# PSUM placement in the first phase's rank and node-statistics set-up, and the wait before its weight matmuls

A Trainium2 kernel in raw Bass, reviewed for correctness before it was run.

## The reference

~~~python
import numpy as np
import jax
import jax.numpy as jnp
def _softmax(x, axis=-1):
    return jax.nn.softmax(x, axis=axis)
def _gelu(x):
    return jax.nn.gelu(x, approximate=True)
def _silu(x):
    return jax.nn.silu(x)
def _sigmoid(x):
    return jax.nn.sigmoid(x)
def _layernorm(x, axis=-1, eps=1e-05):
    m = jnp.mean(x, axis=axis, keepdims=True)
    v = jnp.var(x, axis=axis, keepdims=True)
    return (x - m) / jnp.sqrt(v + eps)
def _scatter_add(tgt, idx, src, axis=0):
    return tgt.at[idx].add(src)
def _segment_sum(src, seg, n):
    return jax.ops.segment_sum(src, seg, n)
kernel_name = 'mk_gnn_resnorm_d4_gnn_r8_596971'
def setup_inputs(seed: int=0):
    np.random.seed(seed)
    _w = jnp.asarray
    def _rec_inputs():
        import jax
        import jax.numpy as jnp
        _gk = jax.random.key(seed)
        x = -0.000202 + 1 * jax.random.normal(jax.random.fold_in(_gk, 1), (6250, 128), jnp.float32)
        _s = jax.random.randint(jax.random.fold_in(_gk, 2), (50000,), 0, 6250, jnp.int32)
        _d = jax.random.randint(jax.random.fold_in(_gk, 3), (50000,), 0, 6250, jnp.int32)
        _loop = jnp.arange(6250, dtype=jnp.int32)
        src = jnp.concatenate([_s, _d, _loop])
        dst = jnp.concatenate([_d, _s, _loop])
        _o = jnp.argsort(dst, stable=True)
        src = src[_o]
        dst = dst[_o]
        edge_weight = jax.random.uniform(jax.random.fold_in(_gk, 13), (106250,), jnp.float32, 0.0, 1)
        return (x, src, dst, edge_weight)
    x, src, dst, edge_weight = _rec_inputs()
    def _L0_gnn_setup():
        import jax, jax.numpy as jnp
        import numpy as np
        N_NODES = 6250
        N_EDGES = 100000
        D_IN = 128
        D_OUT = 128
        key = jax.random.key(seed)
        k1, k2, k3 = jax.random.split(key, 3)
        x = jax.random.normal(k1, (N_NODES, D_IN), dtype=jnp.float32)
        edge_index = jax.random.randint(k2, (2, N_EDGES), 0, N_NODES, dtype=jnp.int64)
        weight = jax.random.normal(k3, (2 * D_IN, D_OUT), dtype=jnp.float32) * (6.0 / (2 * D_IN + D_OUT)) ** 0.5
        return {'x': x, 'edge_index': edge_index, 'weight': weight}
    _L0_gnn_all = _L0_gnn_setup()
    _L0_gnn_in = {k: v for k, v in _L0_gnn_all.items() if k in ('weight',)}
    del _L0_gnn_all
    def _L1_gnn_setup():
        import jax, jax.numpy as jnp
        import numpy as np
        N = 12500
        E = 100000
        D = 128
        key = jax.random.key(seed)
        ks = jax.random.split(key, 12)
        s = lambda fan_in: 1.0 / np.sqrt(fan_in)
        return {'h': jax.random.normal(ks[0], (N, D), dtype=jnp.float32), 'w': jax.random.uniform(ks[1], (E,), dtype=jnp.float32), 'src': jax.random.randint(ks[2], (E,), 0, N, dtype=jnp.int32), 'dst': jax.random.randint(ks[3], (E,), 0, N, dtype=jnp.int32), 'W1': jax.random.uniform(ks[4], (2 * D + 1, D), jnp.float32, -s(2 * D + 1), s(2 * D + 1)), 'b1': jnp.zeros((D,), jnp.float32), 'W2': jax.random.uniform(ks[5], (D, D), jnp.float32, -s(D), s(D)), 'b2': jnp.zeros((D,), jnp.float32), 'U1': jax.random.uniform(ks[6], (2 * D, D), jnp.float32, -s(2 * D), s(2 * D)), 'c1': jnp.zeros((D,), jnp.float32), 'U2': jax.random.uniform(ks[7], (D, D), jnp.float32, -s(D), s(D)), 'c2': jnp.zeros((D,), jnp.float32)}
    _L1_gnn_all = _L1_gnn_setup()
    _L1_gnn_in = {k: v for k, v in _L1_gnn_all.items() if k in ('W1', 'b1', 'W2', 'b2', 'U1', 'c1', 'U2', 'c2')}
    del _L1_gnn_all
    def _L2_gnn_setup():
        import jax, jax.numpy as jnp
        import numpy as np
        N_NODES = 6250
        N_EDGES = 100000
        IN_CH = 128
        OUT_CH = 128
        MLP_HID = 64
        key = jax.random.key(seed)
        ks = jax.random.split(key, 8)
        x = jax.random.normal(ks[0], (N_NODES, IN_CH), dtype=jnp.float32)
        edge_index = jax.random.randint(ks[1], (2, N_EDGES), 0, N_NODES, dtype=jnp.int64)
        s1 = 1.0 / np.sqrt(2 * IN_CH)
        mlp_w1 = jax.random.uniform(ks[2], (2 * IN_CH, MLP_HID), jnp.float32, -s1, s1)
        mlp_b1 = jax.random.uniform(ks[3], (MLP_HID,), jnp.float32, -s1, s1)
        s2 = 1.0 / np.sqrt(MLP_HID)
        mlp_w2 = jax.random.uniform(ks[4], (MLP_HID, 1), jnp.float32, -s2, s2)
        mlp_b2 = jax.random.uniform(ks[5], (1,), jnp.float32, -s2, s2)
        s3 = 1.0 / np.sqrt(IN_CH)
        conv_w = jax.random.uniform(ks[6], (IN_CH, OUT_CH), jnp.float32, -s3, s3)
        conv_b = jnp.zeros((OUT_CH,), jnp.float32)
        return {'x': x, 'edge_index': edge_index, 'mlp_w1': mlp_w1, 'mlp_b1': mlp_b1, 'mlp_w2': mlp_w2, 'mlp_b2': mlp_b2, 'conv_w': conv_w, 'conv_b': conv_b}
    _L2_gnn_all = _L2_gnn_setup()
    _L2_gnn_in = {k: v for k, v in _L2_gnn_all.items() if k in ('mlp_w1', 'mlp_b1', 'mlp_w2', 'mlp_b2', 'conv_w', 'conv_b')}
    del _L2_gnn_all
    def _L3_gnn_setup():
        import jax, jax.numpy as jnp
        import numpy as np
        N = 6250
        E = 100000
        IN_DIM = 128
        HEADS = 4
        OUT_C = 32
        HC = HEADS * OUT_C
        key = jax.random.key(seed)
        ks = jax.random.split(key, 12)
        x = jax.random.normal(ks[0], (N, IN_DIM), dtype=jnp.float32)
        edge_index = jax.random.randint(ks[1], (2, E), 0, N, dtype=jnp.int64)
        s = 1.0 / np.sqrt(IN_DIM)
        Wq = jax.random.normal(ks[2], (IN_DIM, HC), dtype=jnp.float32) * s
        bq = jnp.zeros((HC,), dtype=jnp.float32)
        Wk = jax.random.normal(ks[3], (IN_DIM, HC), dtype=jnp.float32) * s
        bk = jnp.zeros((HC,), dtype=jnp.float32)
        Wv = jax.random.normal(ks[4], (IN_DIM, HC), dtype=jnp.float32) * s
        bv = jnp.zeros((HC,), dtype=jnp.float32)
        Wskip = jax.random.normal(ks[5], (IN_DIM, HC), dtype=jnp.float32) * s
        bskip = jnp.zeros((HC,), dtype=jnp.float32)
        Wbeta = jax.random.normal(ks[6], (3 * HC, 1), dtype=jnp.float32) * (1.0 / np.sqrt(3 * HC))
        return {'x': x, 'edge_index': edge_index, 'Wq': Wq, 'bq': bq, 'Wk': Wk, 'bk': bk, 'Wv': Wv, 'bv': bv, 'Wskip': Wskip, 'bskip': bskip, 'Wbeta': Wbeta}
    _L3_gnn_all = _L3_gnn_setup()
    _L3_gnn_in = {k: v for k, v in _L3_gnn_all.items() if k in ('Wq', 'bq', 'Wk', 'bk', 'Wv', 'bv', 'Wskip', 'bskip', 'Wbeta')}
    del _L3_gnn_all
    return {'x': x, 'src': src, 'dst': dst, 'edge_weight': edge_weight, 'L0_gnn_weight': _L0_gnn_in['weight'], 'L1_gnn_W1': _L1_gnn_in['W1'], 'L1_gnn_b1': _L1_gnn_in['b1'], 'L1_gnn_W2': _L1_gnn_in['W2'], 'L1_gnn_b2': _L1_gnn_in['b2'], 'L1_gnn_U1': _L1_gnn_in['U1'], 'L1_gnn_c1': _L1_gnn_in['c1'], 'L1_gnn_U2': _L1_gnn_in['U2'], 'L1_gnn_c2': _L1_gnn_in['c2'], 'L2_gnn_mlp_w1': _L2_gnn_in['mlp_w1'], 'L2_gnn_mlp_b1': _L2_gnn_in['mlp_b1'], 'L2_gnn_mlp_w2': _L2_gnn_in['mlp_w2'], 'L2_gnn_mlp_b2': _L2_gnn_in['mlp_b2'], 'L2_gnn_conv_w': _L2_gnn_in['conv_w'], 'L2_gnn_conv_b': _L2_gnn_in['conv_b'], 'L3_gnn_Wq': _L3_gnn_in['Wq'], 'L3_gnn_bq': _L3_gnn_in['bq'], 'L3_gnn_Wk': _L3_gnn_in['Wk'], 'L3_gnn_bk': _L3_gnn_in['bk'], 'L3_gnn_Wv': _L3_gnn_in['Wv'], 'L3_gnn_bv': _L3_gnn_in['bv'], 'L3_gnn_Wskip': _L3_gnn_in['Wskip'], 'L3_gnn_bskip': _L3_gnn_in['bskip'], 'L3_gnn_Wbeta': _L3_gnn_in['Wbeta']}
def reference(x, src, dst, edge_weight, L0_gnn_weight, L1_gnn_W1, L1_gnn_b1, L1_gnn_W2, L1_gnn_b2, L1_gnn_U1, L1_gnn_c1, L1_gnn_U2, L1_gnn_c2, L2_gnn_mlp_w1, L2_gnn_mlp_b1, L2_gnn_mlp_w2, L2_gnn_mlp_b2, L2_gnn_conv_w, L2_gnn_conv_b, L3_gnn_Wq, L3_gnn_bq, L3_gnn_Wk, L3_gnn_bk, L3_gnn_Wv, L3_gnn_bv, L3_gnn_Wskip, L3_gnn_bskip, L3_gnn_Wbeta):
    import jax
    import jax.numpy as jnp
    def _L0_gnn_ref(x, edge_index, weight):
        import jax, jax.numpy as jnp
        import numpy as np
        N_NODES = 6250
        N_EDGES = 100000
        D_IN = 128
        D_OUT = 128
        src = edge_index[0]
        dst = edge_index[1]
        n = x.shape[0]
        msgs = x[src]
        agg_sum = jax.ops.segment_sum(msgs, dst, num_segments=n)
        counts = jax.ops.segment_sum(jnp.ones((src.shape[0],), dtype=x.dtype), dst, num_segments=n)
        agg_mean = agg_sum / jnp.maximum(counts, 1.0)[:, None]
        h = jnp.concatenate([x, agg_mean], axis=-1)
        return h @ weight
    def _L1_gnn_ref(h, w, src, dst, W1, b1, W2, b2, U1, c1, U2, c2):
        import jax, jax.numpy as jnp
        import numpy as np
        N = 12500
        E = 100000
        D = 128
        n = h.shape[0]
        msg_in = jnp.concatenate([h[src], h[dst], w[:, None]], axis=1)
        msg = jax.nn.relu(msg_in @ W1 + b1) @ W2 + b2
        agg = jax.ops.segment_max(msg, dst, num_segments=n)
        deg = jax.ops.segment_sum(jnp.ones((dst.shape[0],), jnp.int32), dst, num_segments=n)
        agg = jnp.where((deg > 0)[:, None], agg, jnp.zeros((), h.dtype))
        upd_in = jnp.concatenate([h, agg], axis=1)
        return jax.nn.relu(upd_in @ U1 + c1) @ U2 + c2
    def _L2_gnn_ref(x, edge_index, mlp_w1, mlp_b1, mlp_w2, mlp_b2, conv_w, conv_b):
        import jax, jax.numpy as jnp
        import numpy as np
        N_NODES = 6250
        N_EDGES = 100000
        IN_CH = 128
        OUT_CH = 128
        MLP_HID = 64
        n = x.shape[0]
        row, col = (edge_index[0], edge_index[1])
        edge_feat = jnp.concatenate([x[row], x[col]], axis=-1)
        h = jax.nn.gelu(edge_feat @ mlp_w1 + mlp_b1, approximate=False)
        edge_weight = jax.nn.sigmoid(h @ mlp_w2 + mlp_b2)[:, 0]
        loop = jnp.arange(n, dtype=row.dtype)
        row_f = jnp.concatenate([row, loop])
        col_f = jnp.concatenate([col, loop])
        ew_f = jnp.concatenate([edge_weight, jnp.ones((n,), x.dtype)])
        deg = jax.ops.segment_sum(ew_f, col_f, num_segments=n)
        dinv = jnp.where(deg > 0, jax.lax.rsqrt(deg), 0.0)
        norm = dinv[row_f] * ew_f * dinv[col_f]
        xt = x @ conv_w
        msg = xt[row_f] * norm[:, None]
        out = jax.ops.segment_sum(msg, col_f, num_segments=n)
        return out + conv_b
    def _L3_gnn_ref(x, edge_index, Wq, bq, Wk, bk, Wv, bv, Wskip, bskip, Wbeta):
        import jax, jax.numpy as jnp
        import numpy as np
        N = 6250
        E = 100000
        IN_DIM = 128
        HEADS = 4
        OUT_C = 32
        HC = HEADS * OUT_C
        n = x.shape[0]
        src = edge_index[0]
        dst = edge_index[1]
        q = (x @ Wq + bq).reshape(n, HEADS, OUT_C)
        k = (x @ Wk + bk).reshape(n, HEADS, OUT_C)
        v = (x @ Wv + bv).reshape(n, HEADS, OUT_C)
        score = jnp.einsum('ehc,ehc->eh', q[dst], k[src]) / jnp.sqrt(jnp.asarray(OUT_C, dtype=x.dtype))
        m = jax.ops.segment_max(score, dst, num_segments=n)
        m = jnp.where(jnp.isfinite(m), m, 0.0)
        p = jnp.exp(score - m[dst])
        denom = jax.ops.segment_sum(p, dst, num_segments=n)
        alpha = p / jnp.maximum(denom[dst], 1e-16)
        msg = v[src] * alpha[:, :, None]
        out = jax.ops.segment_sum(msg, dst, num_segments=n)
        out = out.reshape(n, HC)
        x_r = x @ Wskip + bskip
        beta = jax.nn.sigmoid(jnp.concatenate([out, x_r, out - x_r], axis=-1) @ Wbeta)
        return beta * x_r + (1.0 - beta) * out
    edge_index = jnp.stack([src, dst])
    x = _layernorm(x + _L0_gnn_ref(x, edge_index, L0_gnn_weight), axis=-1)
    x = _layernorm(x + _L1_gnn_ref(x, edge_weight, src, dst, L1_gnn_W1, L1_gnn_b1, L1_gnn_W2, L1_gnn_b2, L1_gnn_U1, L1_gnn_c1, L1_gnn_U2, L1_gnn_c2), axis=-1)
    x = _layernorm(x + _L2_gnn_ref(x, edge_index, L2_gnn_mlp_w1, L2_gnn_mlp_b1, L2_gnn_mlp_w2, L2_gnn_mlp_b2, L2_gnn_conv_w, L2_gnn_conv_b), axis=-1)
    x = _layernorm(x + _L3_gnn_ref(x, edge_index, L3_gnn_Wq, L3_gnn_bq, L3_gnn_Wk, L3_gnn_bk, L3_gnn_Wv, L3_gnn_bv, L3_gnn_Wskip, L3_gnn_bskip, L3_gnn_Wbeta), axis=-1)
    return x
_drawn_inputs = setup_inputs
def setup_inputs(seed=0):
    import zlib
    import numpy as np
    out = dict(_drawn_inputs(seed))
    spreads = {'L1_gnn_b1': (0.0, 0.8),
     'L1_gnn_b2': (0.0, 0.36),
     'L1_gnn_c1': (0.0, 0.1),
     'L1_gnn_c2': (0.0, 0.1),
     'L2_gnn_conv_b': (0.0, 0.1),
     'L3_gnn_bq': (0.0, 0.705),
     'L3_gnn_bk': (0.0, 2.0),
     'L3_gnn_bv': (0.0, 0.1),
     'L3_gnn_bskip': (0.0, 0.1)}
    factors = {'edge_weight': 200.0, 'L2_gnn_mlp_w1': 5.279, 'L2_gnn_mlp_b1': 8.0, 'L2_gnn_mlp_w2': 4.758}
    for name, (base, spread) in spreads.items():
        noise = np.random.default_rng([zlib.crc32(name.encode()), seed]).standard_normal(out[name].shape)
        drawn = base * np.exp(spread * noise) if base else spread * noise
        out[name] = jnp.asarray(drawn.astype(out[name].dtype))
    for name, factor in factors.items():
        out[name] = (out[name] * factor).astype(out[name].dtype)
    return out
~~~

## The kernel before

This version failed with a data race:

~~~text
PsumBankConflict: PSUM bank conflict (core 0): PE WRITE(L0_pR1) and the earlier DVE READ(L0_pR1) both use PSUM bank 3, partitions 0-31, and nothing orders them: the earlier instruction is DVE instruction #4 and engine PE is only synchronized with DVE instructions through #3. Two engines may not access one 2048-byte PSUM bank within the same 32-partition quadrant at the same time, reads included and whether or not their bytes overlap (here partitions 0-103 on DVE and 0-127 on PE): the bank is one single-ported RAM per partition and the hardware does not arbitrate. On trn2 the NEFF runs to completion and NRT reports TRAINIUM_NC_ERROR_TYPE_PSUM_COLLISION (NRT_EXEC_COMPLETED_WITH_ERR, code 1004), a colliding read can return corrupted data and a colliding Activation or DVE write is mostly dropped; measured for every pairing of a PE write, an Activation read or write and a DVE read or write in one block, clean across quadrants and across banks. Order the two with a semaphore wait, or put them on different banks. (neuron-cc's scheduler fences such pairs, in a pass concourse does not run; Tile serializes the accesses to each PSUM bank.)
Prior Instruction I-8903 : DVE TensorCopy wait:S[L0_rbefore]>=1 out=[dt.float32@L0_rbefore_set:[[1, 104], [1, 1]]] in=[dt.float32@L0_pR1_set+511:[[512, 104], [1, 1]]]  update:S[L0_rlink]++1
[cut]
~~~

Parts that the change does not touch are left out, as marked.

~~~python
from contextlib import ExitStack
import concourse.bass as bass
from concourse import mybir
F32 = mybir.dt.float32
I32 = mybir.dt.int32
BF16 = mybir.dt.bfloat16
U8 = mybir.dt.uint8
ALU = mybir.AluOpType
ACT = mybir.ActivationFunctionType
AX = mybir.AxisListType.X
P = 128
N, E, D = 6250, 106250, 128
HID = 64
HEADS, HEAD = 4, 32
BT = 4
BE = BT * P
SLOTS = 4
DEEP = 8
KEPT = 3
SET_UP = 32
TILES = -(-E // (P * BT * SLOTS)) * BT * SLOTS
BATCHES = TILES // BT
EP = TILES * P
GT = SLOTS * BT
GE = GT * P
GROUPS = TILES // GT
NT = -(-N // P)
NP = NT * P
NB = -(-NT // BT)
NSLOTS = 3
COMBS = 7
FAR = -3.0e38
EPS = 1e-5
W3 = D + HEADS
W2 = HID + D
LO = 7
HIGH = NP // P
RANK_ROWS = 104
RANK_TILES = TILES // RANK_ROWS
RANKS = NP + BE
# ... lines 41 to 72 left out
class Phase:
# ... lines 74 to 77 left out
    def sb(self, name, shape, dtype=F32):
        return self.ctx.enter_context(self.nc.sbuf_tensor(f"{self.name}_{name}", shape, dtype))
    def ps(self, name, shape=(P, BE), dtype=F32):
        return self.ctx.enter_context(self.nc.psum_tensor(f"{self.name}_{name}", list(shape), dtype))
    def sem(self, name):
        s = self.nc.alloc_semaphore(name=f"{self.name}_{name}")
# ... lines 84 to 107 left out
def build(nc, d, out):
    with ExitStack() as ctx:
        def sb(name, shape, dtype=F32):
            return ctx.enter_context(nc.sbuf_tensor(name, shape, dtype))
        def dram(name, shape, dtype=F32):
            return nc.dram_tensor(name, shape, dtype, kind="Internal").ap()
        g = {}
        g["ident"] = sb("ident", [P, P])
        g["ones"] = sb("ones", [1, P])
        g["src"] = sb("src", [P, TILES + SLOTS * BT], I32)
        g["x"] = sb("x", [P, NT, D])
        g["last"] = sb("last", [P, NT], I32)
        g["first"] = sb("first", [P, NT], I32)
        g["has"] = sb("has", [P, NT])
        g["mean"] = sb("mean", [P, NT])
        g["same_c"] = sb("same_c", [P, TILES], U8)
        g["dlow"], g["dhigh"] = sb("dlow", [P, TILES], BF16), sb("dhigh", [P, TILES], BF16)
# ... lines 125 to 128 left out
        g["follow"] = [sb("w_W1", [P, 2 * D]), sb("w_M1", [P, W2 + HID]), sb("w_Wkvq", [P, 3 * D])]
        g["skip_dot"] = sb("skip_dot", [P, NT])
        wide = {n: sb("b_" + n, [P, w]) for n, w in (("bskip", D), ("W1w", D), ("b2", D), ("c2", D), ("kvq", 3 * D), ("conv_b", D), ("beta", 3 * D), ("m2", 1))}
        g["c1"], g["b1"], g["m1"] = sb("c1", [P, 1]), sb("b1", [P, 1]), sb("m1", [HID, 1])
# ... lines 133 to 150 left out
        g["head_of"] = sb("head_of", [P, -(-TILES // P)], I32)
        g["last3"] = sb("last3", [P, NT], I32)
        g["dinv"] = sb("dinv", [P, NT])
        g["dinv_low"] = sb("dinv_low", [P, 3, HIGH], BF16)
        with ExitStack() as early:
            g["xT"] = early.enter_context(nc.sbuf_tensor("xT_early", [P, NT * P], F32))
            with ExitStack() as first:
                for name, shape, dtype in (("sums", [P, RANKS], F32), ("node_base", [1, NT], I32), ("place", [P, NP], U8), ("lane1", [P, 1], F32)):
                    g[name] = first.enter_context(nc.sbuf_tensor("f_" + name, shape, dtype))
# ... lines 160 to 163 left out
        with ExitStack() as both:
            for name, shape, dtype in (("ew", [P, TILES], F32), ("kept_low", [P, KEPT * (BATCHES // SLOTS), BE], U8), ("lane", [P, 1], F32),
                                       ("row", [P, HIGH], BF16), ("high", [P, TILES], F32)):
                g[name] = both.enter_context(nc.sbuf_tensor("c_" + name, shape, dtype))
            edges_gate(nc, g, g["ew"])
            edges_conv(nc, g, g["ew"])
        g["xT"] = sb("xT", [P, NT * P])
        nodes(nc, g, 2, out)
        edges_attention(nc, d, g)
        nodes(nc, g, 3, out)
class Setup:
    def __init__(self, ph, d, g):
# ... lines 176 to 183 left out
        self.halves = [ph.sb(f"half{j}", [P, TILES], BF16) for j in range(2)]
        (self.s_src, self.s_dst, self.s_w, self.s_x, self.s_same, self.s_id, self.s_mask, self.s_tp, self.s_tc, self.s_link,
         self.s_rim, self.s_open) = (ph.sem(n) for n in ("src", "dst", "w", "x", "same", "id", "mask", "tp", "tc", "slink", "rim", "open"))
        w, wide = g["w"], g["wide"]
        max_in, gate_in, att_in = g["follow"]
        line = lambda a: a.rearrange("(a n) -> a n", a=1)
        self.loads = [
            (w["W0x"][:, :], d["L0_gnn_weight"][0:D, :]), (w["W0a"][:, :], d["L0_gnn_weight"][D:2 * D, :]),
            (max_in[:, 0:D], d["L1_gnn_W1"][0:D, :]), (max_in[:, D:2 * D], d["L1_gnn_W1"][D:2 * D, :]),
# ... lines 193 to 210 left out
            (wide["m2"][:, :], line(d["L2_gnn_mlp_b2"]).to_broadcast([P, 1]))]
        self.loads += [(wide["beta"][:, j * D:(j + 1) * D],
                        d["L3_gnn_Wbeta"][j * D:(j + 1) * D, :].rearrange("n a -> a n").to_broadcast([P, D])) for j in range(3)]
    def sync_first(self, sp):
# ... lines 215 to 222 left out
    def sync_rows(self, sp):
# ... lines 224 to 226 left out
        sp.wait_ge(self.s_mask, 2)
        sp.dma_start(chunk(g["fresh"]), self.far[0][:, :]).then_inc(self.s_w, 16)
        sp.wait_ge(self.s_mask, 3)
        sp.dma_start(chunk(g["ends"]), self.far[1][:, :]).then_inc(self.s_w, 16)
        sp.wait_ge(self.s_mask, 4)
        sp.dma_start(chunk(g["low"]), self.low[:, :]).then_inc(self.s_w, 16)
        sp.dma_start(chunk(g["low8"]), self.low8[:, :]).then_inc(self.s_w, 16)
        for j in range(2):
            sp.wait_ge(self.s_mask, 5 + j)
            sp.dma_start(chunk(g["dst2"][j, :]), self.halves[j][:, :]).then_inc(self.s_w, 16)
        sp.wait_ge(self.s_open, 1)
        sp.dma_start(g["open"].rearrange("(a j) t -> a j t", a=1), self.opens[:, :, :]).then_inc(self.s_w, 16)
        whole = TILES // P
        sp.dma_start(g["head_of"][:, 0:whole], d["dst_lane"][0:1, 0:whole * P].rearrange("a (c p) -> p (a c)", p=P), allow_slow_non_contiguous=True).then_inc(self.s_w, 16)
        sp.dma_start(g["head_of"][0:TILES - whole * P, whole:whole + 1], d["dst_lane"][0:1, whole * P:TILES].rearrange("a p -> p a"), allow_slow_non_contiguous=True).then_inc(self.s_w, 16)
        sp.wait_ge(self.s_same, 16)
    def sync_last(self, sp):
        sp.wait_ge(self.s_w, 16 * (len(self.loads) + 9))
    def scalar_first(self, act, pX):
        d, g = self.d, self.g
        act.dma_start(g["x"][:, :, :], by_tile(d["x"])).then_inc(self.s_x, 16)
        for to, a in self.loads:
            act.dma_start(to, a).then_inc(self.s_w, 16)
        for n in range(NB):
            need(act, self.s_tp, n)
            m = len(tiles_of(n)) * P
            act.activation(g["xT"][:, n * BE:n * BE + m], pX[n % 2][:, 0:m], ACT.Copy).then_inc(self.s_tc, 1)
    def tensor_first(self, pe, pX):
        g = self.g
        pe.wait_ge(self.s_id, 2)
        pe.wait_ge(self.s_x, 16)
        for n in range(NB):
            room(pe, self.s_tc, n, 2)
            for t in tiles_of(n):
                m = pe.transpose(pX[n % 2][:, cols(t - n * BT)], g["x"][:, t, :], g["ident"][:, :])
            m.then_inc(self.s_tp, 1)
        pe.wait_ge(self.s_tc, NB)
    def pool_first(self, gp):
        ident = self.g["ident"]
        gp.memset(ident[:, :], 0.0).then_inc(self.s_id, 1)
        gp.wait_ge(self.s_id, 1)
        gp.affine_select(out=ident[:, :], in_=ident[:, :], compare_op=ALU.not_equal, fill=1.0, base=0,
                         pattern=[[-1, P]], channel_multiplier=1).then_inc(self.s_id, 1)
    def vector_first(self, v):
        g, dst, far, half_i, halves, opens = self.g, self.dst, self.far, self.half_i, self.halves, self.opens
        link = Chain(v, self.s_link)
# ... lines 273 to 291 left out
class Ranks:
    def __init__(self, ph, d, g):
        self.d, self.g = d, g
        rows_of = lambda n: ph.sb(n, [RANK_ROWS, RANK_TILES * P], I32)
        self.now, self.prev = rows_of("rnow"), rows_of("rprev")
        long = RANK_TILES * P
        self.mark, self.cum = g["sums"][0:RANK_ROWS, 0:long], g["sums"][0:RANK_ROWS, long:2 * long]
        self.before, self.base = ph.sb("rbefore", [RANK_ROWS, 1]), ph.sb("rbase", [RANK_ROWS, 2, RANK_TILES])
        self.base_i = ph.sb("rbase_i", [RANK_ROWS, 2, RANK_TILES], I32)
        self.local = ph.sb("rlocal", [P, TILES])
        self.batch_base, self.tile_off = ph.sb("rbatch_base", [1, BATCHES], I32), ph.sb("rtile_off", [1, TILES], I32)
        self.s_rows, self.s_link, self.s_cum, self.s_local, self.s_before, self.s_turned, self.s_lane, self.s_base, self.s_kept, self.s_line = (
            ph.sem(n) for n in ("rrows", "rlink", "rcum", "rlocal", "rbefore", "rturned", "rlane", "rbase", "rkept", "rline"))
    def sync_first(self, sp):
        rows_of = lambda a: a.rearrange("(p i) -> p i", p=RANK_ROWS)
        sp.dma_start(self.now[:, :], rows_of(self.d["dst"][1:1 + EP])).then_inc(self.s_rows, 16)
        sp.dma_start(self.prev[:, :], rows_of(self.d["dst"][0:EP])).then_inc(self.s_rows, 16)
    def sync_lines(self, sp):
        sp.wait_ge(self.s_base, 1)
        sp.dma_start(self.g["batch_base"].rearrange("(p t) -> p t", p=RANK_ROWS), self.base_i[:, 0, 0:RANK_TILES // BT]).then_inc(self.s_kept, 16)
        sp.dma_start(self.g["tile_off"].rearrange("(p t) -> p t", p=RANK_ROWS), self.base_i[:, 1, :]).then_inc(self.s_kept, 16)
        sp.wait_ge(self.s_kept, 32)
        sp.dma_start(self.batch_base[:, :], self.g["batch_base"].unsqueeze(0)).then_inc(self.s_line, 16)
        sp.dma_start(self.tile_off[:, :], self.g["tile_off"].unsqueeze(0)).then_inc(self.s_line, 16)
    def tensor_first(self, pe, tri, s_tri, s_id, pR):
        pe.wait_ge(s_tri, 2)
        pe.wait_ge(self.s_cum, 1)
        pe.matmul(pR[1][0:RANK_ROWS, BE - 1:BE], tri[0:RANK_ROWS, 0:RANK_ROWS], self.cum[:, RANK_TILES * P - 1:RANK_TILES * P], start=True, stop=True).then_inc(self.s_before, 1)
        pe.wait_ge(s_id, 2)
        pe.wait_ge(self.s_local, 1)
        for j in range(RANK_TILES):
            m = pe.transpose(pR[j // BT][:, j % BT * RANK_ROWS:(j % BT + 1) * RANK_ROWS], self.mark[:, cols(j)], self.g["ident"][0:RANK_ROWS, 0:RANK_ROWS])
        m.then_inc(self.s_turned, 1)
    def vector_first(self, v, pR):
        link = Chain(v, self.s_link)
        tiled = lambda a: a.rearrange("p (t e) -> p t e", t=RANK_TILES)
        v.wait_ge(self.s_rows, 32)
        link(v.tensor_tensor(self.mark, self.now[:, :], self.prev[:, :], ALU.not_equal))
        v.tensor_tensor_scan(self.cum, self.mark, self.mark, 0.0, ALU.add, ALU.max).then_inc(self.s_cum, 1)
        v.wait_ge(self.s_cum, 1)
        heads = tiled(self.cum)[:, :, 0]
        v.tensor_tensor(tiled(self.mark), tiled(self.cum), heads.unsqueeze(2).to_broadcast([RANK_ROWS, RANK_TILES, P]), ALU.subtract).then_inc(self.s_local, 1)
        v.wait_ge(self.s_before, 1)
        link(v.tensor_copy(self.before[:, :], pR[1][0:RANK_ROWS, BE - 1:BE]))
        link(v.tensor_scalar(self.base[:, 0, :], heads, self.before[:, 0:1], -1.0, ALU.add, ALU.add))
        batched = lambda a: a.rearrange("p (b t) -> p b t", t=BT)
        own = batched(self.base[:, 0, :])
        link(v.tensor_tensor(batched(self.base[:, 1, :]), own, own[:, :, 0:1].to_broadcast([RANK_ROWS, RANK_TILES // BT, BT]), ALU.subtract))
        link(v.tensor_copy(self.base_i[:, 0, 0:RANK_TILES // BT], own[:, :, 0]))
        v.tensor_copy(self.base_i[:, 1, :], self.base[:, 1, :]).then_inc(self.s_base, 1)
        v.wait_ge(self.s_turned, 1)
        by_turn = self.local[:, :].rearrange("e (p j) -> e j p", j=RANK_TILES)
        for h in range(RANK_TILES // BT):
            v.tensor_copy(by_turn[:, h * BT:(h + 1) * BT, :], pR[h][:, 0:BT * RANK_ROWS].rearrange("e (j p) -> e j p", j=BT)).then_inc(self.s_lane, 1)
        v.wait_ge(self.s_lane, RANK_TILES // BT)
class NodeEdges:
    HT = 2 * BT
    STEPS = TILES // HT
    HOTS = 4
    def __init__(self, ph, d, g):
        self.d, self.g = d, g
        self.dst, self.work = (ph.sb(n, [P, TILES], I32) for n in ("dst", "dwork"))
        self.low, self.high = g["dlow"], g["dhigh"]
        self.row_i, self.row = ph.sb("row_i", [P, P], I32), ph.ps("row", (P, BE))
        self.hot_low = [ph.sb(f"hotl{k}", [P, self.HT, P], BF16) for k in range(self.HOTS)]
        self.hot_high = [ph.sb(f"hoth{k}", [P, self.HT, HIGH], BF16) for k in range(self.HOTS)]
        self.nought, self.unit = ph.sb("nought", [P, P], BF16), ph.sb("unit", [P, P], BF16)
        self.count = ph.sb("count", [P, HIGH])
        self.upto, self.before = ph.sb("upto", [HIGH, P]), ph.sb("before", [HIGH, 1])
        self.tri = ph.sb("tri", [P, P])
        self.all, self.near = ph.sb("all", [P, 1]), ph.sb("near", [P, NT])
        self.lane_i = ph.sb("nlane_i", [P, 1], I32)
        self.place8 = ph.sb("place8", [NT, P], U8)
        self.sofar, self.base, self.unit_row = ph.sb("sofar", [1, NT]), ph.sb("nbase", [1, NT]), ph.sb("unit_row", [1, NT])
        self.a, self.b, self.c, self.e, self.f = (ph.sb(n, [P, NT]) for n in ("ta", "tb", "tc", "te", "tf"))
        self.first_i, self.part_i, self.last_i = (ph.sb(n, [P, NT], I32) for n in ("firsti", "parti", "lasti"))
        self.zero = ph.sb("zeros", [P, D])
        self.p_count, self.p_turn = ph.ps("pH", (P, BE)), ph.ps("pG", (P, BE))
        self.s_fill = ph.slot_sems("fill", 2)
        (self.s_dst, self.s_iota, self.s_tri, self.s_zero, self.s_made, self.s_hot, self.s_hist, self.s_off,
         self.s_tail, self.s_link, self.s_count, self.s_cum, self.s_has, self.s_near, self.s_place, self.s_row, self.s_spread) = (
            ph.sem(n) for n in ("ndst", "iota", "tri", "zero", "made", "hot", "hist", "offd", "tail", "link", "count", "cum", "has", "near", "place",
                                "prow", "pspread"))
    def pool_before(self, gp):
        gp.memset(self.zero[:, :], 0.0).then_inc(self.s_zero, 1)
        gp.iota(self.row_i[:, :], [[1, P]], base=0, channel_multiplier=0).then_inc(self.s_iota, 1)
        gp.iota(self.lane_i[:, :], [[1, 1]], base=1, channel_multiplier=1).then_inc(self.s_iota, 1)
        gp.memset(self.tri[:, :], 1.0).then_inc(self.s_tri, 1)
        gp.wait_ge(self.s_tri, 1)
        gp.affine_select(out=self.tri[:, :], in_=self.tri[:, :], compare_op=ALU.is_gt, fill=0.0, base=0,
                         pattern=[[1, P]], channel_multiplier=-1).then_inc(self.s_tri, 1)
    def sync_before(self, sp):
        sp.dma_start(self.dst[:, :], self.d["dst_lane"]).then_inc(self.s_dst, 16)
# ... lines 385 to 392 left out
    def sync_after(self, sp):
        sp.wait_ge(self.s_place, 1)
        sp.dma_start(self.g["place_row"].rearrange("(t p) -> t p", p=P), self.place8[:, :]).then_inc(self.s_row, 16)
        sp.wait_ge(self.s_row, 16)
        sp.dma_start(self.g["place"][:, :], self.g["place_row"].unsqueeze(0).to_broadcast([P, NP])).then_inc(self.s_spread, 16)
# ... lines 398 to 425 left out
    def tensor_before(self, pe):
        pe.wait_ge(self.s_made, 2)
        pe.matmul(self.p_count[:, 0:HIGH], self.nought[:, :], self.nought[:, 0:HIGH], start=True, stop=False, skip_group_check=True)
    def tensor_stage(self, pe):
        def count(n, k, r):
            need(pe, self.s_hot, n)
            h = k % self.HOTS
            for t in range(self.HT):
                m = pe.matmul(self.p_count[:, 0:HIGH], self.hot_low[h][:, t, :], self.hot_high[h][:, t, :],
                              start=False, stop=False, skip_group_check=True)
            m.then_inc(self.s_hist, 1)
        return count
    def tensor_after(self, pe):
        pe.matmul(self.p_count[:, 0:HIGH], self.nought[:, :], self.nought[:, 0:HIGH], start=False, stop=True, skip_group_check=True).then_inc(self.s_tail, 1)
        pe.wait_ge(self.s_count, 1)
        pe.transpose(self.p_turn[0:HIGH, 0:P], self.count[:, :], self.g["ident"][:, :]).then_inc(self.s_tail, 1)
        pe.wait_ge(self.s_cum, 1)
        pe.wait_ge(self.s_tri, 2)
        pe.matmul(self.p_turn[0:HIGH, P:P + 1], self.tri[0:HIGH, 0:HIGH], self.upto[:, P - 1:P], start=True, stop=True).then_inc(self.s_tail, 1)
        pe.wait_ge(self.s_off, 1)
        pe.transpose(self.p_turn[:, 2 * P:2 * P + HIGH], self.upto[:, :], self.g["ident"][0:HIGH, 0:HIGH]).then_inc(self.s_tail, 1)
        pe.wait_ge(self.s_has, 1)
        pe.matmul(self.p_turn[:, 3 * P:3 * P + NT], self.tri[:, :], self.g["has"][:, :], start=True, stop=True)
        pe.matmul(self.p_turn[0:1, 3 * P + HIGH:3 * P + 2 * HIGH], self.all[:, :], self.g["has"][:, :], start=True, stop=True).then_inc(self.s_tail, 1)
        pe.wait_ge(self.s_near, 1)
        pe.transpose(self.p_turn[0:NT, 0:P], self.near[:, :], self.g["ident"][:, :]).then_inc(self.s_tail, 1)
    def vector_after(self, v):
        g, link = self.g, Chain(v, self.s_link)
        a, b, c, e, f = self.a, self.b, self.c, self.e, self.f
        v.wait_ge(self.s_tail, 1)
        v.tensor_copy(self.count[:, :], self.p_count[:, 0:HIGH]).then_inc(self.s_count, 1)
        v.wait_ge(self.s_tail, 2)
        v.tensor_tensor_scan(self.upto[:, :], self.unit[0:HIGH, :], self.p_turn[0:HIGH, 0:P], 0.0, ALU.mult, ALU.add).then_inc(self.s_cum, 1)
        v.wait_ge(self.s_tail, 3)
        link(v.tensor_copy(self.before[:, :], self.p_turn[0:HIGH, P:P + 1]))
        v.tensor_scalar(self.upto[:, :], self.upto[:, :], self.before[:, 0:1], None, ALU.add).then_inc(self.s_off, 1)
        def row_of(edges_i):
            link(v.tensor_scalar(self.part_i[:, :], edges_i, LO, None, ALU.arith_shift_right))
            link(v.tensor_copy(b[:, :], self.part_i[:, :]))
            link(v.tensor_scalar(self.part_i[:, :], edges_i, P - 1, None, ALU.bitwise_and))
            link(v.tensor_copy(a[:, :], self.part_i[:, :]))
            link(v.scalar_tensor_tensor(a[:, :], a[:, :], float(TILES), b[:, :], ALU.mult, ALU.add))
        v.wait_ge(self.s_tail, 4)
        link(v.tensor_copy(a[:, :], self.p_turn[:, 2 * P:2 * P + HIGH]))
        link(v.tensor_tensor(b[:, :], a[:, :], self.count[:, :], ALU.subtract))
        link(v.tensor_copy(self.first_i[:, :], b[:, :]))
        link(v.tensor_scalar(g["has"][:, :], self.count[:, :], 0.0, None, ALU.is_gt))
        v.sem_inc(self.s_has, 1)
        v.wait_ge(self.s_tail, 5)
        link(v.tensor_scalar(self.near[:, :], self.p_turn[:, 3 * P:3 * P + NT], 1.0, None, ALU.add))
        v.tensor_tensor(self.near[:, :], self.near[:, :], g["has"][:, :], ALU.mult).then_inc(self.s_near, 1)
        per_tile = self.p_turn[0:1, 3 * P + HIGH:3 * P + 2 * HIGH]
        link(v.tensor_tensor_scan(self.sofar[:, :], self.unit_row[:, :], per_tile, 0.0, ALU.mult, ALU.add))
        link(v.tensor_tensor(self.base[:, :], self.sofar[:, :], per_tile, ALU.subtract))
        link(v.tensor_copy(g["node_base"][:, :], self.base[:, :]))
        v.wait_ge(self.s_tail, 6)
        v.tensor_copy(self.place8[:, :], self.p_turn[0:NT, 0:P]).then_inc(self.s_place, 1)
        link(v.tensor_scalar(c[:, :], self.count[:, :], 1.0, None, ALU.max))
        link(v.reciprocal(b[:, :], c[:, :]))
        link(v.tensor_tensor(g["mean"][:, :], b[:, :], g["has"][:, :], ALU.mult))
        link(v.tensor_scalar(a[:, :], a[:, :], -1.0, 0.0, ALU.add, ALU.max))
        link(v.tensor_copy(self.last_i[:, :], a[:, :]))
        row_of(self.last_i[:, :])
        link(v.tensor_copy(g["last"][:, :], a[:, :]))
        link(v.tensor_copy(e[:, :], a[:, :]))
        link(v.tensor_copy(f[:, :], b[:, :]))
        row_of(self.first_i[:, :])
        link(v.tensor_tensor(c[:, :], f[:, :], b[:, :], ALU.not_equal))
        link(v.tensor_scalar(f[:, :], f[:, :], float(EP), None, ALU.add))
        link(v.tensor_tensor(f[:, :], f[:, :], e[:, :], ALU.subtract))
        link(v.tensor_tensor(f[:, :], f[:, :], c[:, :], ALU.mult))
        link(v.tensor_tensor(f[:, :], f[:, :], e[:, :], ALU.add))
        link(v.tensor_copy(g["last3"][:, :], f[:, :]))
        link(v.tensor_scalar(a[:, :], a[:, :], float(-EP), None, ALU.add))
        link(v.tensor_tensor(a[:, :], a[:, :], g["has"][:, :], ALU.mult))
        link(v.tensor_scalar(a[:, :], a[:, :], float(EP), None, ALU.add))
        link(v.tensor_copy(g["first"][:, :], a[:, :]))
def edge_buffers(ph, width, depth=DEEP):
    gath = [ph.sb(f"gath{k}", [P, BT, width]) for k in range(depth)]
    return gath, ph.slot_sems("gath", depth), ph.sem("go")
def gatherer(gp, g, table, gath, s_gath, s_go, s_free, pace, s_copied=None):
    depth = len(gath)
    for n in range(BATCHES):
        k, r = n % depth, n // depth
# ... lines 510 to 524 left out
def start_of(acc, n, k):
    return 0.0 if isinstance(n, int) and n == 0 else acc[(k - 1) % len(acc)][:, BE - 1:BE]
def edges_sum(nc, d, g):
    with Phase(nc, "L0") as ph:
        gath, s_gath, s_go = edge_buffers(ph, D)
        pick = [ph.sb(f"pick{k}", [P, BT, P]) for k in range(SLOTS)]
        pW = [ph.ps(f"pW{k}") for k in range(2)]
        pR = [ph.ps(f"pR{k}") for k in range(2)]
        s_turn, s_pick, s_add, s_zero = (ph.sem(n) for n in ("turn", "pick", "add", "cleared"))
        pX = [ph.ps("pX"), pW[1]]
        setup, beside, ranks = Setup(ph, d, g), NodeEdges(ph, d, g), Ranks(ph, d, g)
        half = beside.STEPS
        s_own, s_added = ph.sem("own"), ph.sem("added")
        sums = g["sums"]
        turns = [half + j * 2 * DEEP for j in range(5)] + [BATCHES]
        stretches = [(turns[j], turns[j + 1], range(3 * j, min(3 * j + 3, NB))) for j in range(5)]
        block = ph.block()
        @block.sync
        def _(sp):
            setup.sync_first(sp)
            ranks.sync_first(sp)
            beside.sync_before(sp)
            ranks.sync_lines(sp)
            setup.sync_rows(sp)
            pipeline(sp, BATCHES, DEEP, [(0, beside.sync_stage(sp))])
            beside.sync_after(sp)
            beside.all_filled(sp)
            setup.sync_last(sp)
        @block.gpsimd
        def _(gp):
            setup.pool_first(gp)
            beside.pool_before(gp)
            gp.wait_ge(setup.s_src, 16)
            gatherer(gp, g, d["x"], gath, s_gath, s_go, s_turn, [(s_turn, 11, SET_UP)])
        @block.tensor
        def _(pe):
            ranks.tensor_first(pe, beside.tri, beside.s_tri, setup.s_id, pR)
            setup.tensor_first(pe, pX)
            def into_ranks(n, k, r):
                need(pe, s_pick, n)
                room(pe, s_add, n, 2)
                pe.matmul(pW[k % 2][:, :], beside.nought[:, :], nought_row, start=True, stop=False, skip_group_check=True)
                landed(pe, s_gath, k, r, BT)
                for t in range(BT):
                    at = pe.value_load(ranks.tile_off[0:1, bass.ds(n * BT + t, 1)], min_val=0, max_val=BE - P) if t else 0
                    m = pe.matmul(pW[k % 2][:, bass.ds(at, P)], gath[k][:, t, :], pick[k % SLOTS][:, t, :], start=False, stop=t == BT - 1, skip_group_check=True)
                m.then_inc(s_turn, 1)
            nought_row = beside.nought[:, 0:1].to_broadcast([P, BE])
            beside.tensor_before(pe)
            pe.wait_ge(ranks.s_line, 32)
            pipeline(pe, half, DEEP, [(0, into_ranks), (1, beside.tensor_stage(pe))])
            beside.tensor_after(pe)
            for first, end, parts in stretches:
                for n in parts:
                    room(pe, s_added, n, 1)
                    for t in tiles_of(n):
                        m = pe.matmul(pX[0][:, cols(t - n * BT)], g["xT"][:, cols(t)], g["w"]["W0x"][:, :], start=True, stop=True)
                    m.then_inc(s_own, 1)
                pipeline(pe, end, DEEP, [(0, into_ranks)], first=first)
        @block.vector
        def _(v):
            row = beside.row[:, 0:P]
            def marks(n, k, r):
                room(v, s_turn, n, SLOTS)
                v.tensor_tensor(pick[k % SLOTS][:, :, :], row.unsqueeze(1).to_broadcast([P, BT, P]),
                                ranks.local[:, bass.ds(n * BT, BT)].unsqueeze(2).to_broadcast([P, BT, P]), ALU.is_equal).then_inc(s_pick, 1)
            def add(n, k, r):
                at = v.value_load(ranks.batch_base[0:1, bass.ds(n, 1)], min_val=0, max_val=NP - 1)
                need(v, s_turn, n)
                room(v, s_add, n, 1)
                here = sums[:, bass.ds(at, BE)]
                v.tensor_tensor(here, here, pW[k % 2][:, :], ALU.add).then_inc(s_add, 1)
            ranks.vector_first(v, pR)
            setup.vector_first(v)
            v.memset(sums[:, :], 0.0).then_inc(s_zero, 1)
            beside.vector_before(v)
            v.wait_ge(s_zero, 1)
            v.wait_ge(ranks.s_line, 32)
            pipeline(v, half, DEEP, [(0, marks), (0, beside.vector_stage(v)), (1, add)])
            beside.vector_after(v)
            for first, end, parts in stretches:
                for n in parts:
                    need(v, s_own, n)
                    m = len(tiles_of(n))
                    mine = g["x"][:, n * BT:n * BT + m, :]
                    v.tensor_tensor(mine, pX[0][:, 0:m * P].rearrange("p (t f) -> p t f", t=m), mine, ALU.add).then_inc(s_added, 1)
                pipeline(v, end, DEEP, [(0, marks), (1, add)], first=first)
        @block.scalar
        def _(act):
            setup.scalar_first(act, pX)
def turn_back(pe, g, acc, pB, s_acc, s_back, s_ret):
    def ret(n, k, r):
        need(pe, s_acc, n)
        room(pe, s_back, n, 2)
        for t in range(BT):
            m = pe.transpose(pB[k % 2][:, cols(t)], acc[k][:, cols(t)], g["ident"][:, :])
        m.then_inc(s_ret, 1)
    return ret
# ... lines 623 to 633 left out
def all_stored(eng, s_out):
    for k in range(len(s_out)):
        eng.wait_ge(s_out[k], 16 * BATCHES // len(s_out))
def edges_conv(nc, g, ew):
    with Phase(nc, "L2") as ph:
# ... lines 639 to 691 left out
        def _(pe):
# ... lines 693 to 703 left out
            def turn(n, k, r):
                need(pe, s_scale, n)
                room(pe, s_scan, n, 2)
                for t in range(BT):
                    m = pe.transpose(pT[k % 2][:, cols(t)], scaled[k][:, t, :], g["ident"][:, :])
                m.then_inc(s_turn, 1)
            pipeline(pe, BATCHES, SLOTS, [(0, look), (3, turn), (5, turn_back(pe, g, acc, pB, s_scan, s_back, s_ret))])
# ... lines 711 to 754 left out
def edges_max(nc, d, g):
    w = g["w"]
    with Phase(nc, "L1") as ph:
# ... lines 758 to 794 left out
        def _(pe):
            def turn_seed(n, k, r):
                landed(pe, s_seed, k, r)
                room(pe, s_dest, n, 2)
                for t in range(BT):
                    m = pe.transpose(pS[k % 2][:, cols(t)], seed[k][:, cols(t)], g["ident"][:, :])
                m.then_inc(s_turns, 1)
            def turn(n, k, r):
                need(pe, s_sent, n)
                room(pe, s_pre, n, 2)
                for t in range(BT):
                    m = pe.transpose(pA[k % 2][:, cols(t)], sent[k][:, cols(t)], g["ident"][:, :])
                m.then_inc(s_turn, 1)
            def message(n, k, r):
# ... lines 809 to 811 left out
            for n in range(NB):
                room(pe, s_kept, n, 2)
                m = len(tiles_of(n)) * P
                pe.matmul(pB[n % 2][:, 0:m], w["U1x"][:, :], g["xT"][:, n * BE:n * BE + m], start=True, stop=True).then_inc(s_own, 1)
            pe.wait_ge(s_kept, NB)
# ... lines 817 to 848 left out
        def _(act):
# ... lines 850 to 853 left out
            for n in range(NB):
                need(act, s_own, n)
                m = len(tiles_of(n)) * P
                act.activation(g["xT"][:, n * BE:n * BE + m], pB[n % 2][:, 0:m], ACT.Identity, bias=g["c1"][:, 0:1]).then_inc(s_kept, 1)
            def mark_fresh(n, k, r):
# ... lines 859 to 865 left out
def edges_gate(nc, g, ew):
    w = g["w"]
    H = slice(0, HID)
    ONE = 3 * HIGH
    with Phase(nc, "L2a") as ph:
# ... lines 871 to 880 left out
        row_i, lane_i, work = ph.sb("row_i", [P, P], I32), ph.sb("lane_i", [P, 1], I32), ph.sb("work", [P, TILES], I32)
        deg, left = ph.sb("deg", [P, NT]), ph.sb("left", [P, HIGH])
        pA = [ph.ps(f"pA{k}") for k in range(2)]
        pS = [ph.ps(f"pS{k}") for k in range(2)]
# ... lines 885 to 913 left out
        def _(pe):
            def turn(n, k, r):
# ... lines 916 to 919 left out
                for t in range(BT):
                    m = pe.transpose(pS[k % 2][H, cols(t)], seed[h][:, t * HID:(t + 1) * HID], g["ident"][:, :])
                m.then_inc(s_turns, 1)
                landed(pe, s_gath, k, r, BT)
                room(pe, s_pre, n, 2)
                pe.sem_inc(s_tgo, 1)
                for t in range(BT):
                    m = pe.transpose(pA[k % 2][H, cols(t)], gath[k][:, t, H], g["ident"][:, :])
                m.then_inc(s_turn, 1)
            def dot(n, k, r):
# ... lines 930 to 945 left out
        def _(v):
# ... lines 947 to 956 left out
            for n in range(NB):
                m = len(tiles_of(n))
                mine = g["x"][:, n * BT:n * BT + m, :]
                v.tensor_tensor(mine, mine, g["wide"]["conv_b"][:, :].unsqueeze(1).to_broadcast([P, m, D]), ALU.add)
# ... lines 961 to 1025 left out
GROW = GT * HEADS
# ... lines 1027 to 1031 left out
def edges_attention(nc, d, g):
    rings, LONG = DEEP // SLOTS, 2 * DEEP
    on_deep = lambda f: lambda n, k, r: f(n, k % DEEP, r * (LONG // DEEP) + k // DEEP)
    with Phase(nc, "L3") as ph:
# ... lines 1036 to 1057 left out
        pD, pG, pP, pF = (ph.ps(n) for n in ("pD", "pG", "pP", "pF"))
        pQ, pR = [ph.ps(f"pQ{k}") for k in range(2)], [ph.ps(f"pR{k}") for k in range(2)]
        (s_lane, s_const, s_iota, s_link, s_headg, s_headw, s_dst, s_same, s_query, s_prod, s_score, s_turns, s_top, s_ref, s_diff, s_prob, s_turnp,
         s_pv, s_den, s_diag, s_rep, s_low, s_high, s_edge, s_backl, s_back, s_kept, s_gap, s_expo, s_fixed, s_turnf, s_fix, s_join, s_rest, s_tgo, s_probe, s_wide, s_sgo) = (ph.sem(n) for n in (
# ... lines 1062 to 1115 left out
        def _(pe):
# ... lines 1117 to 1129 left out
            def turn_scores(q, k, r):
# ... lines 1131 to 1133 left out
                pe.sem_inc(s_tgo, 1)
                pe.transpose(pG[0:GROW, 0:P], score[k][:, :], g["ident"][:, :]).then_inc(s_turns, 1)
            def turn_probs(q, k, r):
                need(pe, s_prob, q)
                room(pe, s_pv, q * SLOTS + SLOTS - 1, SLOTS)
                room(pe, s_probe, q, 1)
                pe.sem_inc(s_tgo, 1)
                pe.transpose(pP[:, 0:GROW], prob[k][:, :], g["ident"][0:GROW, 0:GROW]).then_inc(s_turnp, 1)
            def turn_rims(q, k, r):
                need(pe, s_diag, q)
# ... lines 1144 to 1147 left out
                for j in range(2):
                    pe.matmul(pF[:, j * GT:(j + 1) * GT], rim[k][:, j, 0:D], g["ident"][0:GT, 0:GT], start=True, stop=True)
                    m = pe.matmul(pF[:, (2 + j) * GT:(3 + j) * GT], den[k][:, j, :], g["ident"][0:GT, 0:GT], start=True, stop=True)
                m.then_inc(s_rep, 1)
            def total(n, k, r):
                need(pe, s_pv, n)
                need(pe, s_den, n)
                for half, (s_done, s_free) in enumerate(((s_low, s_backl), (s_high, s_back))):
                    room(pe, s_free, n, 1)
                    for t in (2 * half, 2 * half + 1):
                        at = (t % 2) * W3
                        m = pe.matmul(pR[half][:, at:at + W3], same[k][:, cols(t)], pv[k % 2][:, t, :], start=True, stop=True)
                    m.then_inc(s_done, 1)
            def turn_fix(q, k, r):
# ... lines 1162 to 1255 left out
        def _(act):
# ... lines 1257 to 1274 left out
            def store(n, k, r):
                h, q = short(k, r)
                need(act, s_low, n)
                stored(act, s_out, h, q)
                act.activation(back[h][:, 0:2, :], pR[0][:, 0:2 * W3].rearrange("p (t f) -> p t f", t=2), ACT.Copy).then_inc(s_backl, 1)
                need(act, s_high, n)
                act.activation(back[h][:, 2:4, :], pR[1][:, 0:2 * W3].rearrange("p (t f) -> p t f", t=2), ACT.Copy).then_inc(s_back, 1)
                need(act, s_backl, n)
                need(act, s_back, n)
# ... lines 1284 to 1598 left out
OUT_RUNS = [0, 4, *range(12, NT - 12, 8), NT - 7, NT - 3, NT]
def nodes_out(nc, ph, g, out, table, index):
    wide = g["wide"]
    RUNS, MOST = len(OUT_RUNS) - 1, 8
# ... lines 1603 to 1699 left out
_WEIGHTS = ["L0_gnn_weight", "L1_gnn_W1", "L1_gnn_b1", "L1_gnn_W2", "L1_gnn_b2", "L1_gnn_U1", "L1_gnn_c1", "L1_gnn_U2", "L1_gnn_c2",
            "L2_gnn_mlp_w1", "L2_gnn_mlp_b1", "L2_gnn_mlp_w2", "L2_gnn_mlp_b2", "L2_gnn_conv_w", "L2_gnn_conv_b",
            "L3_gnn_Wq", "L3_gnn_bq", "L3_gnn_Wk", "L3_gnn_bk", "L3_gnn_Wv", "L3_gnn_bv", "L3_gnn_Wskip", "L3_gnn_bskip", "L3_gnn_Wbeta"]
def kernel(**inputs):
# ... lines 1704 to 1728 left out
    d = {n: nc.dram_tensor("in_" + n, a.shape, _mybir.dt.from_np(a.dtype), kind="ExternalInput").ap() for n, a in arrays.items()}
    out = nc.dram_tensor("out_0", (N, D), F32, kind="ExternalOutput").ap()
# ... lines 1731 to 1734 left out
~~~

## The change

The first phase ranks the sorted edges by destination node, builds per-node counts and sums gathered features into rank-ordered columns. The change gives the prefix of row totals its own bank (`pW[0]`), apart from the `pR` banks that take the turned ranks. It also sends the last node-statistics transpose to the count bank, which is free by then. TensorE now waits for all weight loads before it computes `x @ W0x` between stretches of edge batches.

~~~diff
--- before.py
+++ after.py
@@ -312,18 +312,18 @@
         sp.dma_start(self.g["tile_off"].rearrange("(p t) -> p t", p=RANK_ROWS), self.base_i[:, 1, :]).then_inc(self.s_kept, 16)
         sp.wait_ge(self.s_kept, 32)
         sp.dma_start(self.batch_base[:, :], self.g["batch_base"].unsqueeze(0)).then_inc(self.s_line, 16)
         sp.dma_start(self.tile_off[:, :], self.g["tile_off"].unsqueeze(0)).then_inc(self.s_line, 16)
-    def tensor_first(self, pe, tri, s_tri, s_id, pR):
+    def tensor_first(self, pe, tri, s_tri, s_id, pR, p_before):
         pe.wait_ge(s_tri, 2)
         pe.wait_ge(self.s_cum, 1)
-        pe.matmul(pR[1][0:RANK_ROWS, BE - 1:BE], tri[0:RANK_ROWS, 0:RANK_ROWS], self.cum[:, RANK_TILES * P - 1:RANK_TILES * P], start=True, stop=True).then_inc(self.s_before, 1)
+        pe.matmul(p_before[0:RANK_ROWS, 0:1], tri[0:RANK_ROWS, 0:RANK_ROWS], self.cum[:, RANK_TILES * P - 1:RANK_TILES * P], start=True, stop=True).then_inc(self.s_before, 1)
         pe.wait_ge(s_id, 2)
         pe.wait_ge(self.s_local, 1)
         for j in range(RANK_TILES):
             m = pe.transpose(pR[j // BT][:, j % BT * RANK_ROWS:(j % BT + 1) * RANK_ROWS], self.mark[:, cols(j)], self.g["ident"][0:RANK_ROWS, 0:RANK_ROWS])
         m.then_inc(self.s_turned, 1)
-    def vector_first(self, v, pR):
+    def vector_first(self, v, pR, p_before):
         link = Chain(v, self.s_link)
         tiled = lambda a: a.rearrange("p (t e) -> p t e", t=RANK_TILES)
         v.wait_ge(self.s_rows, 32)
         link(v.tensor_tensor(self.mark, self.now[:, :], self.prev[:, :], ALU.not_equal))
@@ -331,9 +331,9 @@
         v.wait_ge(self.s_cum, 1)
         heads = tiled(self.cum)[:, :, 0]
         v.tensor_tensor(tiled(self.mark), tiled(self.cum), heads.unsqueeze(2).to_broadcast([RANK_ROWS, RANK_TILES, P]), ALU.subtract).then_inc(self.s_local, 1)
         v.wait_ge(self.s_before, 1)
-        link(v.tensor_copy(self.before[:, :], pR[1][0:RANK_ROWS, BE - 1:BE]))
+        link(v.tensor_copy(self.before[:, :], p_before[0:RANK_ROWS, 0:1]))
         link(v.tensor_scalar(self.base[:, 0, :], heads, self.before[:, 0:1], -1.0, ALU.add, ALU.add))
         batched = lambda a: a.rearrange("p (b t) -> p b t", t=BT)
         own = batched(self.base[:, 0, :])
         link(v.tensor_tensor(batched(self.base[:, 1, :]), own, own[:, :, 0:1].to_broadcast([RANK_ROWS, RANK_TILES // BT, BT]), ALU.subtract))
@@ -447,9 +447,9 @@
         pe.wait_ge(self.s_has, 1)
         pe.matmul(self.p_turn[:, 3 * P:3 * P + NT], self.tri[:, :], self.g["has"][:, :], start=True, stop=True)
         pe.matmul(self.p_turn[0:1, 3 * P + HIGH:3 * P + 2 * HIGH], self.all[:, :], self.g["has"][:, :], start=True, stop=True).then_inc(self.s_tail, 1)
         pe.wait_ge(self.s_near, 1)
-        pe.transpose(self.p_turn[0:NT, 0:P], self.near[:, :], self.g["ident"][:, :]).then_inc(self.s_tail, 1)
+        pe.transpose(self.p_count[0:NT, 0:P], self.near[:, :], self.g["ident"][:, :]).then_inc(self.s_tail, 1)
     def vector_after(self, v):
         g, link = self.g, Chain(v, self.s_link)
         a, b, c, e, f = self.a, self.b, self.c, self.e, self.f
         v.wait_ge(self.s_tail, 1)
@@ -478,9 +478,9 @@
         link(v.tensor_tensor_scan(self.sofar[:, :], self.unit_row[:, :], per_tile, 0.0, ALU.mult, ALU.add))
         link(v.tensor_tensor(self.base[:, :], self.sofar[:, :], per_tile, ALU.subtract))
         link(v.tensor_copy(g["node_base"][:, :], self.base[:, :]))
         v.wait_ge(self.s_tail, 6)
-        v.tensor_copy(self.place8[:, :], self.p_turn[0:NT, 0:P]).then_inc(self.s_place, 1)
+        v.tensor_copy(self.place8[:, :], self.p_count[0:NT, 0:P]).then_inc(self.s_place, 1)
         link(v.tensor_scalar(c[:, :], self.count[:, :], 1.0, None, ALU.max))
         link(v.reciprocal(b[:, :], c[:, :]))
         link(v.tensor_tensor(g["mean"][:, :], b[:, :], g["has"][:, :], ALU.mult))
         link(v.tensor_scalar(a[:, :], a[:, :], -1.0, 0.0, ALU.add, ALU.max))
@@ -557,9 +557,9 @@
             gp.wait_ge(setup.s_src, 16)
             gatherer(gp, g, d["x"], gath, s_gath, s_go, s_turn, [(s_turn, 11, SET_UP)])
         @block.tensor
         def _(pe):
-            ranks.tensor_first(pe, beside.tri, beside.s_tri, setup.s_id, pR)
+            ranks.tensor_first(pe, beside.tri, beside.s_tri, setup.s_id, pR, pW[0])
             setup.tensor_first(pe, pX)
             def into_ranks(n, k, r):
                 need(pe, s_pick, n)
                 room(pe, s_add, n, 2)
@@ -573,8 +573,9 @@
             beside.tensor_before(pe)
             pe.wait_ge(ranks.s_line, 32)
             pipeline(pe, half, DEEP, [(0, into_ranks), (1, beside.tensor_stage(pe))])
             beside.tensor_after(pe)
+            pe.wait_ge(setup.s_w, 16 * (len(setup.loads) + 9))
             for first, end, parts in stretches:
                 for n in parts:
                     room(pe, s_added, n, 1)
                     for t in tiles_of(n):
@@ -593,9 +594,9 @@
                 need(v, s_turn, n)
                 room(v, s_add, n, 1)
                 here = sums[:, bass.ds(at, BE)]
                 v.tensor_tensor(here, here, pW[k % 2][:, :], ALU.add).then_inc(s_add, 1)
-            ranks.vector_first(v, pR)
+            ranks.vector_first(v, pR, pW[0])
             setup.vector_first(v)
             v.memset(sums[:, :], 0.0).then_inc(s_zero, 1)
             beside.vector_before(v)
             v.wait_ge(s_zero, 1)
~~~

## The check

The check is the build for the chip, then a run in the instruction-level simulator with its race detector on. The run must end, and the outputs must be finite and agree with the reference within bounds. The ways it can end:

A. it passes
B. a data race: two accesses to the same memory (SBUF, PSUM or DRAM) that nothing orders, a PSUM bank conflict among them
C. a semaphore race: a wait that different increments can meet, or an increment or clear that is not ordered with a wait and can change what the wait sees
D. deadlock or hang: instructions wait on each other for ever, whether the build finds the cycle, the simulator stops, or the run times out
E. NaN or inf turns up in an output or on the way
F. wrong values: finite, but they differ from the reference by more than the check allows
G. a read of memory that was never written or still holds another tile's data, or an access out of bounds
H. the build refuses the kernel: no space, an operand or instruction that the hardware rules do not allow, or a check of the builder such as low-precision accumulation
I. the chip stops the program with an error

## The review, before the run

Sizes: TILES = 832, BATCHES = 208, RANK_TILES = 8, NT = HIGH = 49, NB = 13, `half` = 104. Phase L0 holds eight full-bank PSUM tensors: pW0, pW1, pR0, pR1, pX, row, pH (`p_count`) and pG (`p_turn`).

**The reported conflict.** The prefix matmul now writes `p_before[0:RANK_ROWS, 0:1]`, which is pW[0]. DVE copies it after `v.wait_ge(self.s_before, 1)`. The eight transposes that follow go to pR0 and pR1, which DVE reads only after `s_turned`. `setup.tensor_first` uses pX and pW[1], not pW[0].

The next PE write to pW[0] is batch 0 of `into_ranks`. It follows `pe.wait_ge(ranks.s_line, 32)` and `need(pe, s_pick, n)`. `s_line` depends on `s_base`, which DVE raises after the linked copy of `before`. The bank is ordered.

**pW[1] as pX[1].** ACT reads it, and PE ends `tensor_first` with `pe.wait_ge(self.s_tc, NB)` before `into_ranks` touches it.

**p_turn and p_count.** In the old code the sixth PE step wrote `p_turn` on `s_near`, while DVE was still to read `per_tile` twice from that bank. The transpose now goes to `p_count[0:NT, 0:P]`.
- DVE's only earlier read of `p_count` raises `s_count`, and PE waited for that before its second tail step.
- The accumulation group there is closed with `stop=True`. DVE reads the transpose after `s_tail` reaches 6.
- Earlier `p_turn` steps alternate through `s_cum`, `s_off` and `s_has`. Each is raised after DVE's last read of the step, assuming `Chain` waits at once.
- The tri and all-ones matmuls share `s_tail` 5, raised on the later one.

**Weight wait.** `s_w` receives one increment of 16 per entry in `loads`. It receives nine more in `sync_rows`: fresh, ends, low, low8, dst2 twice, open, head_of twice. PE waits for the full total, as `sync_last` does, so no partial mix of completions can satisfy it. ACT issues the loads ahead of its activations, and SP issues the nine before its pipeline. Neither depends on PE passing this point, so no cycle arises. Every W0x read is after the wait.

**Stretches.** Turns are 104, 120, 136, 152, 168, 208, and parts 0..12 cover NB = 13. pX[0] alternates through `room(pe, s_added, n, 1)` and `need(v, s_own, n)`. Both engines take parts before pipeline in the same order, so no deadlock. `g["x"]` is overwritten only after `s_own`, long after PE's transposes read it.

**Sums and picks.**
- `mark` and `cum` live in `sums`, and the memset follows the wait on `s_turned`.
- `add` waits for `s_turn`, and for its predecessor through `room(v, s_add, n, 1)`.
- PE reuses pW after `room(pe, s_add, n, 2)`.
- The window `at + BE` reaches at most 6271 + 512 = 6783, inside RANKS = 6784.
- Tile offsets are bounded by BE − P = 384.

**Uninitialised reads.** Each pR bank is filled over 4·104 = 416 columns and read over the same. pW[0] is read at the single column written. The zero matmul fills all of pW before each add.

**Numerics.** The strict triangle `tri` gives an exclusive prefix. `local` and `by_turn` use the same (p j) order as the flat tile index. Counts are exact in fp32, and `place8` is at most 128.

**Least trust.** The later phases and the node phase that consumes `place` and `node_base` are mostly not shown. The old run stopped at PE's write to `pR1`, so that run checked nothing after it. The visible later code orders its banks well: in attention's `total`, the halves use separate banks with `s_low`/`s_backl` and `s_high`/`s_back`. An unseen second conflict is the main risk.

Chances: A 62%, B 18%, C 3%, D 3%, E 1%, F 7%, G 3%, H 2%, I 1%.

Forecast: A

## The result

The version passed the check. It also gave the right result on a Trainium2 chip.

## Why

**The reported conflict.** In the earlier version the prefix matmul wrote column 511 of pR1. DVE copied it after `v.wait_ge(self.s_before, 1)`. PE went on past `pe.wait_ge(self.s_local, 1)`, which the subtraction ahead of that copy raises. That agrees with the tool's "only synchronized with DVE instructions through #3" for a copy numbered #4. The transposes for j = 4 to 7 then wrote pR1 while the copy might still be reading. Disjoint columns did not help, because the conflict is per bank and quadrant.

The prefix is now in pW[0], and the eight transposes still go to pR0 and pR1. PE next writes pW[0] in batch 0 of `into_ranks`, after `pe.wait_ge(ranks.s_line, 32)`. Behind that wait stand `s_kept`, then `s_base`, which DVE raises only after the linked copy. pW[1] would have needed a different argument. It doubles as pX[1], and `setup.tensor_first` writes it soon after the rank transposes, long before the `s_line` wait. Using pW[1] is not run.

**The statistics bank.** DVE raises `s_near` before two reads of `per_tile`, which lies in `p_turn`. The old sixth tail step waited only for `s_near` and then wrote partitions 0 to 48 of the same bank. By reading, that is the same kind of conflict in quadrant 0. The earlier run stopped before it, so no run shows it fail.

The step now writes `self.p_count[0:NT, 0:P]`. DVE's one earlier read of that bank in the printed code raises `s_count`, and PE waited for `s_count` before its second tail step. The accumulation group there was closed by the first tail step, and its counts are by then in `self.count`, so nothing is lost by overwriting it. DVE reads the result after `v.wait_ge(self.s_tail, 6)`. Moving only the write or only the read would have had DVE read a bank that does not hold this transpose (not run); both lines moved.

**The weights.** ACT's queue loads `W0x`, and PE reads it in the stretches. The new line waits for `16 * (len(setup.loads) + 9)`. The nine are the `s_w` transfers printed in `sync_rows`: fresh, ends, low, low8, two halves, open and two for head_of. All these transfers share one semaphore, so only the full total says that a given weight has landed. The DMA page of the Trainium skill says as much of transfers that share a semaphore. A smaller count could have been met by other transfers (not run). A larger one would never be met (not run).

The wait adds no cycle. ACT issues its loads ahead of its activations. SP issues its nine in `sync_rows`, ahead of its batch pipeline, and PE reaches the wait only after the first 104 batches. None of those transfers needs PE to get past it.

**The rest of the phase.** The eight full-bank tensors fill all eight PSUM banks, so reuse was the only place left for the prefix. pX[0] alternates through `room(pe, s_added, n, 1)` and `need(v, s_own, n)`. Five stretches cover 13 groups of node tiles in the same order on both engines. The widest window ends at 6271 + 512 = 6783, within 6784 columns.

**Not settled.** The three edits were run only together. The two runs show that the `pR1` conflict was real and that the whole version passes the check. They do not show that the second and third edits were needed. An ordering for `W0x` through a part left out above cannot be excluded for the old version.

## On a chip

Here the chip run gave the right result for the inputs tried. The PSUM page of the Trainium skill says that neither data nor written-bits are reset between kernels of a process. The printed code of this phase meets that for its matmul groups by opening each with `start=True`. Its `pe.transpose` calls print no such flag, so for them the code shown does not settle the point.

## The review in hindsight

The review forecast A and was right. The deciding step was to follow the new home of the prefix to its next PE write: "The next PE write to pW[0] is batch 0 of `into_ranks`". It closed that with `s_line` and `s_base`. It also separated pW[0] from pW[1], the bank shared with pX.

It saw why the sixth tail step was moved out of `p_turn`, naming the two `per_tile` reads that come after `s_near`. It counted nine transfers beyond `loads` for the new wait and checked that none of them depends on PE passing that wait.

Its 18% for a further race rested on the point that the earlier run had checked nothing past its first conflict. That was a fair reserve. One small gap is that it did not say whether the old version lacked any order for `W0x`, so the purpose of the third edit stays implicit.

## What to carry to other kernels

When a PSUM bank conflict is repaired by moving a result, trace the new bank to the accesses before and after it by every other engine, reads and aliases included, and name the wait that orders each. Disjoint columns of one bank do not separate two engines: the earlier run failed on column 511 against other columns of the same bank. A run that stops at its first conflict says nothing of later ones, so look for the same shape elsewhere: a semaphore raised before the last read of a bank that the waiter then writes. When many transfers in flight together share one semaphore, a count below their full total does not say which of them have landed.
